# A change to a kernel

A Trainium2 kernel in raw Bass. Each change is traced through the code before it is run; then its result is given, and at the end why.

## The inputs

The reference program's inputs, by name, type and shape:

~~~text
L0_attn_x: float32 [2, 4096, 512]
L0_attn_wq: float32 [512, 512]
L0_attn_wk: float32 [512, 512]
L0_attn_wv: float32 [512, 512]
L0_attn_wo: float32 [512, 512]
L0_attn_wg1: float32 [512, 128]
L0_attn_wg2: float32 [128, 512]
L0_attn_norm_w: float32 [512]
L0_ffn_W_r: float32 [512, 512]
L0_ffn_W_k: float32 [512, 512]
L0_ffn_W_v: float32 [512, 512]
L0_ffn_mu_r: float32 [512]
L0_ffn_mu_k: float32 [512]
L0_c: float32 [2, 512]
L0_wmod: float32 [512, 3072]
~~~

## The kernel

This version passes the check below. Parts that the changes do not touch are left out, as marked.

~~~python
import concourse.bass as bass
from concourse import mybir
from contextlib import ExitStack
F32 = mybir.dt.float32
F32R = mybir.dt.float32r
I32 = mybir.dt.int32
ALU = mybir.AluOpType
ACT = mybir.ActivationFunctionType
P = 128
B, T, E = 2, 4096, 512
H = 4
KT = E // P
TB = 256
NC = TB // P
NB = B * T // TB
BPB = NB // B
G = H * NC
# ... lines 18 to 21 left out
NM = 10
# ... lines 23 to 27 left out
def adaln_kernel(nc, x, wq, wk, wv, wo, wg1, wg2, norm_w, W_r, W_k, W_v, mu_r, mu_k, c, wmod, out):
    xf = x.rearrange("b t e -> (b t) e")
    of = out.rearrange("b t e -> (b t) e")
    x2d = nc.dram_tensor("x2_scratch", (B * T, E), F32, kind="Internal").ap()
    base = nc.sbuf_base + (-nc.sbuf_base) % 64
    def at(name, shape, kb, dt=F32):
        return nc.alloc_sbuf_tensor_at(name, shape, dt, offset=base + int(kb * 1024))
    def sem(ctx, name):
        return ctx.enter_context(nc.semaphore(name))
# ... lines 37 to 39 left out
    with ExitStack() as top:
        bank = [top.enter_context(nc.psum_tensor(f"bank{n}", [P, 512], F32)) for n in range(6)]
# ... lines 42 to 46 left out
        vec = at("vec", [P, (B + 3) * KT], 1)
        scl = [at(f"scl{n}", [P, B, KT], 1.125 + n / 32) for n in range(2)]
        sft = [at(f"sft{n}", [P, B, KT], 1.1875 + n / 32) for n in range(2)]
        mhalf = at("mhalf", [P, NC], 1.25)
        ones = at("ones", [P, P], 1.5)
        gab = at("gab", [P, 2 * B, E], 2)
        xs = at("xs", [P, XS, NC * E], 10)
        xn = at("xn", [P, NC, E], 26)
# ... lines 55 to 60 left out
        W = {}
        for name, kt, n, kb in (("q", KT, E, 30), ("k", KT, E, 46), ("v", KT, E, 62), ("o", KT, E, 78),
                                ("g1", KT, P, 94), ("g2", 1, E, 98)):
            W[name] = [at(f"w{name}_{part}", [P, kt, n], kb + i * kt * n / 256, F32R) for i, part in enumerate(("hi", "lo"))]
        blocks(nc, at, sem, wait, locals())
def chunk(ln, n, ch):
    return ln["xs"][:, n % XS, ch * E:(ch + 1) * E]
def rows(n):
    return slice(n % NB * TB, (n % NB + 1) * TB)
def ln_load(sp, ln, src, n):
    sp.dma_start(ln["xs"][:, n % XS, :].rearrange("p (c e) -> p c e", c=NC),
# ... lines 72 to 77 left out
def ln_var(dve, ln, n):
# ... lines 79 to 83 left out
    dve.tensor_scalar(ln["ve"][:, :], ln["mv"][:, :, 1], EPS, None, ALU.add).then_inc(ln["ve_ready"], 1)
# ... lines 85 to 87 left out
def ln_apply(dve, ln, n):
    dve.wait_ge(ln["rstd"], n + 1)
    for ch in range(NC):
        last = dve.tensor_scalar(ln["xn"][:, ch, :], chunk(ln, n, ch), ln["mv"][:, ch, 0:1], ln["rs"][:, ch:ch + 1],
                                 ALU.subtract, ALU.mult)
# ... lines 93 to 105 left out
def blocks(nc, at, sem, wait, env):
    bank, lbank, ident, mhalf, masks, ident32 = (
        env[n] for n in ("bank", "lbank", "ident", "mhalf", "masks", "ident32"))
    W, gab, scl, sft, xf, x2d, of = (env[n] for n in ("W", "gab", "scl", "sft", "xf", "x2d", "of"))
    ln, xs, xn = (env[n] for n in ("ln", "xs", "xn"))
    mur, muk = (env["vec"][:, (B + n) * KT:(B + n + 1) * KT] for n in (1, 2))
    cT, nw = env["vec"][:, 0:B * KT], env["vec"][:, B * KT:(B + 1) * KT]
    lvl2, wmod, ones = (env[n] for n in ("lvl2", "wmod", "ones"))
    LAST = NB - 1
# ... lines 115 to 121 stand in the diff
        csig = at("csig", [P, B * KT], 134.5)
        csil = at("csil", [P, B, KT], 1.46875)
        mean_m = at("mean_m", [P, P], 135)
        maskf = at("maskf", [P, 5, 64], 136)
        mean_sb = at("mean_sb", [P, E], 146)
        nwm = at("nwm", [P, KT, P], 148)
        diag = [at(f"diag{n}", [P, B * KT, P], kb) for n, kb in enumerate((178, 202))]
        warm = at("warm", [P, 1], 207.4375)
        graw, gmag, gsgn = (at(name, [P, 2 * B * KT], 207.21875 + n / 16) for n, name in enumerate(("graw", "gmag", "gsgn")))
        small_in, vec_turned, vec_sb, sig_ready, silu_ready, const_set, step_pool = (
            sem(ctx, n) for n in ("small_in", "vec_turned", "vec_sb", "sig_ready", "silu_ready", "const_set", "step_pool"))
        mod_in = [sem(ctx, f"mod_in{n}") for n in range(6)]
        w_in, w_hi, w_lo = ({name: sem(ctx, f"w{name}_{what}") for name in w_raw} for what in ("in", "hi_set", "lo_set"))
        mod_cols, mod_set, gates_sb, mag, sgn, floor, gates_set, diag_set, gates_spread, gab_set = (
            sem(ctx, n) for n in ("mod_cols", "mod_set", "gates_sb", "mag", "sgn", "floor", "gates_set", "diag_set", "gates_spread", "gab_set"))
        nwm_set, mean_ready, mean_copied, wo_centred = (
            sem(ctx, n) for n in ("nwm_set", "mean_ready", "mean_copied", "wo_centred"))
        hF = at("hF", [P, KT, TB], 102)
        hT = [at(f"hT_{part}", [P, KT, TB], 106 + 4 * i, F32R) for i, part in enumerate(("hi", "lo"))]
        QX = at("QX", [P, G, QB, 96], 114)
        Q, Qo = (QX[:, :, :, 0:32], QX[:, :, :, 64:96]), (QX[:, :, :, 32:48], QX[:, :, :, 48:64])
        X = QX[:, :, :, 32:64]
        Qf = at("Qf", [P, G, P], 126)
        K = [at(f"K{n}", [P, G, P], 130 + 4 * n) for n in range(2)]
        f = at("f", [P, G, P], 138)
        V = [at(f"V{n}", [P, NC, E], 142 + 4 * n) for n in range(2)]
        og = [at(f"og{n}", [P, NC, E], 150 + 4 * n) for n in range(2)]
        g1 = [at(f"g1_{part}", [P, TB], 158 + i, F32R) for i, part in enumerate(("hi", "lo"))]
        Tot = at("Tot", [P, G * P], 160)
        TS = at("TS", [P, 312], 206)
        twice = at("twice", [P, 2, 16], 207.5, I32)
        T = {2: Tot[:, 0:512], 8: TS[:, 0:128], 32: TS[:, 256:288], 64: TS[:, 288:304], 128: TS[:, 304:312]}
        D = {2: Tot[:, 512:1024], 8: TS[:, 128:256]}
        A = at("A", [P, G, P], 164)
        A32 = at("A32", [P, G, 32], 168)
# ... lines 157 to 161 left out
        S = [at(f"S{n}", [P, H, P], 174 + 2 * n) for n in range(NC)]
        ogT = [at(f"ogT_{part}", [P, NC, KT, P], 178 + 4 * i, F32R) for i, part in enumerate(("hi", "lo"))]
        y = at("y", [P, NC, E], 186)
        raw = {name: at(f"raw_f{name}", [P, KT, E], kb) for name, kb in (("k", 190), ("r", 198), ("v", 190))}
        F = {name: [at(f"f{name}_{part}", [P, KT, E], kb + 8 * i, F32R) for i, part in enumerate(("hi", "lo"))]
             for name, kb in (("k", 30), ("r", 46), ("v", 62))}
# ... lines 168 to 173 left out
        r = at("r", [P, NC, E], 150)
# ... lines 175 to 179 left out
        h_full, q_sig, k_f, v_sb, g1_hi, gate_sb, kt_sb, ogt_hi, merged_act, qf_sb = (
            sem(ctx, n) for n in ("h_full", "q_sig", "k_f", "v_sb", "g1_hi", "gate_sb", "kt_sb", "ogt_hi", "merged_act", "qf_sb"))
        h_hi, q_sb, qodd, f_eq, f_sb, level, merged, g1_lo, ogt_lo, s_mid, s_new, og_sb, sto_s, varo, ve_o, y_sb = (
            sem(ctx, n) for n in ("h_hi", "q_sb", "qodd", "f_eq", "f_sb", "level", "merged", "g1_lo", "ogt_lo",
# ... lines 184 to 186 left out
        raw_in = {name: sem(ctx, f"raw_f{name}_in") for name in "krv"}
# ... lines 188 to 192 left out
        r_gb, x3, x_set, tabs = (sem(ctx, n) for n in ("r_gb", "x3", "x_set", "tabs"))
        def level_bank(idx, par):
            return lbank[(idx + par) % 2]
        def near(par):
            return level_bank(1, par)[:, 0:G * 48].rearrange("p (g t) -> p g t", g=G)
# ... lines 198 to 201 left out
        with nc.Block() as block:
            @block.sync
            def _(sp):
                def store(n):
                    if n < NB:
                        sp.wait_ge(x2_sb, 2 * (n + 1))
                    else:
                        sp.wait_ge(x3, 2 * (n - NB + 1))
                    dst = x2d if n < NB else of
                    sp.dma_start(dst[rows(n), :].rearrange("(c p) e -> p c e", p=P),
                                 xs[:, n % XS, :].rearrange("p (c e) -> p c e", c=NC)).then_inc(x_out[n % 2], 16)
                def store_halves(n):
                    for ch in range(NC):
                        sp.wait_ge(x3, 2 * (n - NB) + ch + 1)
                        sp.dma_start(of[rows(n), :][ch * P:(ch + 1) * P, :], chunk(ln, n, ch)).then_inc(x_out[n % 2], 16)
                def rows_in(dst, src, done):
                    sp.dma_start(dst[:, :, :], src.rearrange("(k p) n -> p k n", p=P)).then_inc(done, 16)
                def mod_load(v):
                    rows_in(mod_raw[v], wmod[:, v * E:(v + 1) * E], mod_in[v])
                sp.dma_start(vrows[0:B * KT, :], env["c"].rearrange("b (k p) -> (b k) p", p=P)).then_inc(small_in, 16)
                sp.dma_start(vrows[(B + 1) * KT:(B + 2) * KT, :], env["mu_r"].rearrange("(k p) -> k p", p=P)).then_inc(small_in, 16)
# ... lines 223 to 241 stand in the diff
                    if n + 2 < 2 * NB:
# ... lines 243 to 248 stand in the diff
                    if n > 0:
                        store(n - 1)
                store(2 * NB - 2)
                store_halves(2 * NB - 1)
                sp.wait_ge(x_out[0], 16 * NB)
                sp.wait_ge(x_out[1], 16 * (NB + 1))
            @block.gpsimd
            def _(pool):
# ... lines 257 to 259 left out
                def add(n, ch):
                    pool.wait_ge(y_sb, 2 * n + ch + 1)
                    dst = chunk(ln, n, ch)
                    pool.tensor_tensor(out=dst, in0=dst, in1=y[:, ch, :], op=ALU.add).then_inc(x2_sb, 1)
                def gate_b(m, ch):
# ... lines 265 to 267 left out
                    pool.tensor_tensor(out=r[:, ch, :], in0=r[:, ch, :], in1=gab[:, m // BPB + B, :], op=ALU.mult).then_inc(r_gb, 1)
                def add3(m, ch):
                    pool.wait_ge(rv, 2 * m + ch + 1)
                    dst = chunk(ln, NB + m, ch)
                    pool.tensor_tensor(out=dst, in0=dst, in1=r[:, ch, :], op=ALU.add).then_inc(x3, 1)
                def attention_body(n):
# ... lines 274 to 276 left out
                    if n > 0:
                        add(n - 1, 0)
                    if n > 0:
                        add(n - 1, 1)
                def crossing():
                    rstd_o(LAST - 1)
                    add(LAST - 1, 0)
                    add(LAST - 1, 1)
# ... lines 285 to 291 left out
                    for ch in range(NC):
                        add(LAST, ch)
# ... lines 294 to 302 left out
                pool.memset(mean_m[:, :], 1.0 / E).then_inc(step_pool, 1)
# ... lines 304 to 310 left out
                pool.tensor_tensor(out=nwm[:, :, :], in0=mean_m[:, :].unsqueeze(1).to_broadcast([P, KT, P]),
                                   in1=nw.unsqueeze(2).to_broadcast([P, KT, P]), op=ALU.mult).then_inc(nwm_set, 1)
# ... lines 313 to 327 left out
            def _(act):
                def h_affine(n):
                    act.wait_ge(h_lo, n) if n > 0 else None
                    for k in range(KT):
# ... lines 332 to 334 left out
                        act.activation(hF[:, k, :], src, ACT.Identity, scale=scl[0][:, n // BPB, k:k + 1],
                                       bias=sft[0][:, n // BPB, k:k + 1]).then_inc(h_full, 1)
                def h2_affine(m, banks):
                    act.wait_ge(halo, m + 1)
                    for k in range(KT):
                        if k % 2 == 0:
                            act.wait_ge(mm["t1"], 2 * (NB + m) + k // 2 + 1)
                        last = act.activation(h2[:, k, 1:TB + 1], banks[k // 2][:, (k % 2) * TB:(k % 2 + 1) * TB], ACT.Identity,
                                              scale=scl[1][:, m // BPB, k:k + 1], bias=sft[1][:, m // BPB, k:k + 1])
# ... lines 344 to 354 left out
                def v_copy(n, par, ch):
                    act.wait_ge(mm["v"], 2 * n + ch + 1)
                    act.copy(V[par][:, ch, :], bank[ch][:, :]).then_inc(v_sb, 1)
                def g1_high(n):
                    act.wait_ge(mm["g1"], n + 1)
                    act.copy(g1[0][:, :], bank[2][:, 0:TB]).then_inc(g1_hi, 1)
# ... lines 361 to 364 left out
                def ogt_high(n, ch):
                    act.wait_ge(mm["t2"], 2 * n + ch + 1)
                    act.copy(ogT[0][:, ch, :, :].rearrange("p k t -> p (k t)"), bank[ch][:, :]).then_inc(ogt_hi, 1)
                def spread_diagonal(n):
                    act.wait_ge(merged, NM * (n + 1))
                    wait(act, mm["o"], 2 * n)
                    for b in range(QB):
                        quad = slice(32 * b, 32 * b + 32)
                        last = act.copy(A[quad, :, quad], A32[quad, :, :])
                    last.then_inc(merged_act, 1)
                def merge_32(n, par):
                    act.wait_ge(mm["lvl"], NL * n + 4)
                    src = level_bank(4, par)[:, 0:G * 16].rearrange("p (g t) -> p g t", t=32)
                    for q in range(2):
                        for o in range(2):
                            tile = slice(64 * q + 32 * o, 64 * q + 32 * o + 32)
                            last = act.copy(A[64 * q:64 * q + 32, o::2, 64 * q + 32:64 * q + 64], src[tile, :, :])
                    last.then_inc(merged_act, 1)
                def q_final(n, par):
                    act.wait_ge(level, NU * n + 4)
                    act.copy(Qf[:, :, 0:64].rearrange("p g (b t) -> p g b t", b=2), Q[par][:, :, 0:2, :]).then_inc(qf_sb, 1)
                def merge_64(n, par):
                    act.wait_ge(mm["lvl"], NL * n + 5)
                    src = level_bank(5, par)[:, 0:G * 32].rearrange("p (g t) -> p g t", t=32)
                    for c in range(2):
                        last = act.copy(A[0:64, :, 64 + 32 * c:96 + 32 * c], src[64 * c:64 * c + 64, :, :])
                    last.then_inc(merged_act, 1)
                def keys_turned(n, ch):
                    act.wait_ge(mm["kt"], kept(n, ch))
                    act.copy(Kt[:, ch, :, :].rearrange("p h t -> p (h t)"), bank[4 + ch][:, :]).then_inc(kt_sb, 1)
                def weight_high(name):
                    act.wait_ge(raw_in[name], 16)
                    act.wait_ge(mm[{"k": "q", "r": "k", "v": "v"}[name]], 2 * NB)
                    act.copy(F[name][0][:, :, :], raw[name][:, :, :]).then_inc(fw_hi[name], 1)
                def high(m, name):
# ... lines 400 to 405 left out
                    act.copy(part[0][:, :, :], full[:, :, :]).then_inc(done, 1)
# ... lines 407 to 415 left out
                def ka_high(m, pair):
# ... lines 417 to 420 left out
                    act.copy(ka[0][:, 2 * pair:2 * pair + 2, :], rl[:, 2 * pair:2 * pair + 2, :]).then_inc(ka_hi, 1)
# ... lines 422 to 425 left out
                def gate_copy(n, src):
                    act.wait_ge(gates_spread, n + 1)
                    act.copy(gab[:, n, :], src[:, :]).then_inc(gab_set, 1)
                def attention_body(n):
# ... lines 430 to 433 left out
                    if n == 0:
                        act.wait_ge(w_lo["v"], 1)
                    for pair in range(2):
                        q_gate(n + 1, 1 - par, pair)
                    k_and_f(n + 1, 1 - par, 0)
# ... lines 439 to 453 stand in the diff
                    q_final(n, par)
                    merge_64(n, par)
                    g1_high(n + 1)
# ... lines 457 to 460 left out
                    for ch in range(NC):
                        gate(n + 1, 1 - par, ch)
                    if n + 2 < NB:
# ... lines 464 to 473 stand in the diff
                    ogt_high(n - 1, 1)
                    high(0, "k")
                    weight_high("v")
# ... lines 477 to 515 left out
                def split_high(name, part, of):
                    act.wait_ge(w_in[name], 16)
                    dst, src = W[name][0], w_raw[name]
                    if of == 2:
                        cols = slice(part * E // 2, (part + 1) * E // 2)
                        act.copy(dst[:, :, cols], src[:, :, cols]).then_inc(w_hi[name], 1)
                    else:
                        act.copy(dst[:, :, :], src[:, :, :]).then_inc(w_hi[name], 1)
                act.dma_start(vrows[B * KT:(B + 1) * KT, :], env["norm_w"].rearrange("(k p) -> k p", p=P)).then_inc(small_in, 16)
                act.dma_start(vrows[(B + 2) * KT:(B + 3) * KT, :], env["mu_k"].rearrange("(k p) -> k p", p=P)).then_inc(small_in, 16)
# ... lines 526 to 529 left out
                act.wait_ge(mod_set, 2)
# ... lines 531 to 549 left out
                act.copy(mean_sb[:, :], lbank[0][:, :]).then_inc(mean_copied, 1)
# ... lines 551 to 557 left out
            def _(dve):
# ... lines 559 to 564 left out
                def q_silu(n, par, pair):
                    dve.wait_ge(q_sig, 2 * n + pair + 1)
                    dst = Q[par][:, 4 * pair:4 * pair + 4, :, :]
                    dve.scalar_tensor_tensor(out=dst, in0=bank[2 + pair][:, :].rearrange("p (g b t) -> p g b t", b=QB, t=32),
                                             scalar=QSCALE, in1=dst,
                                             op0=ALU.mult, op1=ALU.mult).then_inc(q_sb, 1)
                def f_signed(n, par, pair, eq):
                    dve.wait_ge(k_f, 2 * n + pair + 1)
                    dst = f[:, 4 * pair:4 * pair + 4, :].rearrange("p g t -> p (g t)")
                    wait(dve, f_sb, 2 * n + pair)
                    dve.tensor_scalar(eq, dst, 0.5, 2.0, ALU.is_equal, ALU.mult).then_inc(f_eq, 1)
                    dve.wait_ge(f_eq, 2 * n + pair + 1)
                    dve.scalar_tensor_tensor(out=dst, in0=eq, scalar=-1.0, in1=dst,
                                             op0=ALU.add, op1=ALU.mult).then_inc(f_sb, 1)
                def q_odd(n, par):
                    dve.wait_ge(f_sb, 2 * (n + 1))
                    dve.wait_ge(q_sb, 2 * (n + 1))
                    dve.tensor_tensor(out=Qo[par], in0=Q[par][:, :, :, 1::2],
                                      in1=f[:, :, :].rearrange("p g (b t) -> p g b t", b=QB)[:, :, :, 1::2],
                                      op=ALU.mult).then_inc(qodd, 1)
# ... lines 585 to 588 left out
                def ogt_low(n, ch):
                    dve.wait_ge(ogt_hi, 2 * n + ch + 1)
                    dve.tensor_tensor(out=ogT[1][:, ch, :, :].rearrange("p k t -> p (k t)"), in0=bank[ch][:, :],
                                      in1=ogT[0][:, ch, :, :].rearrange("p k t -> p (k t)").bitcast(F32),
                                      op=ALU.subtract).then_inc(ogt_lo, 1)
                def wo_scale(n, ch, src):
# ... lines 595 to 597 left out
                        dve.wait_ge(gab_set, 2)
                    wait(dve, x2_sb, 2 * (n - 1) + ch + 1)
                    dve.scalar_tensor_tensor(out=y[:, ch, :], in0=src[:, :], scalar=rso[:, ch:ch + 1],
                                             in1=gab[:, n // BPB, :],
# ... lines 602 to 614 stand in the diff
                def fours(t):
                    return t.rearrange("p (n four) -> p n four", four=4)
                def spread_over(t, m):
                    return t.rearrange("p (gb n) -> p gb n", gb=G * QB).unsqueeze(3).to_broadcast([P, G * QB, 8 // m, m])
                def quarters(view, m):
                    return view.rearrange("p g b (n four m) -> p (g b) n four m", four=4, m=m)
                def neighbours(n, i):
                    m = PAIRS[i]
# ... lines 623 to 628 stand in the diff
                    dve.wait_ge(level, NU * n + i + 1)
                    dve.tensor_tensor(out=x[:, :, :, 1, :], in0=q[:, :, :, 3, :], in1=spread_over(t[:, :, 2], m), op=ALU.mult)
                    dve.tensor_tensor(out=x[:, :, :, 2, :], in0=q[:, :, :, 2, :], in1=spread_over(t[:, :, 1], m), op=ALU.mult)
                    dve.wait_ge(tabs, 9 * n + 4 * i + 2)
                    dve.tensor_tensor(out=x[:, :, :, 3, :], in0=q[:, :, :, 3, :], in1=spread_over(d[:, :, 1], m), op=ALU.mult
                                      ).then_inc(x_set, 1)
                def joint(n, i):
                    m = PAIRS[i]
                    t, d = fours(T[m]), fours(D[m])
                    dve.wait_ge(x_set, 2 * n + i + 1)
                    dve.tensor_tensor(out=d[:, :, 3], in0=d[:, :, 0], in1=t[:, :, 2], op=ALU.mult).then_inc(tabs, 1)
                    dve.tensor_tensor(out=t[:, :, 1], in0=d[:, :, 1], in1=t[:, :, 3], op=ALU.mult).then_inc(tabs, 1)
                    dve.tensor_tensor(out=T[4 * m], in0=d[:, :, 0], in1=d[:, :, 2], op=ALU.mult).then_inc(tabs, 1)
                def pair_update(n, par, i):
                    m = PAIRS[i]
                    t, d, q, x = fours(T[m]), fours(D[m]), quarters(Q[par], m), quarters(X, m)
                    kk = K[par][:, :, :].rearrange("p g t -> p (g t)").rearrange("p (n four m) -> p n four m", four=4, m=m)
                    dve.wait_ge(mm["lvl"], NL * n + 2 + i)
                    dve.wait_ge(tabs, 9 * n + 4 * i + 5)
                    dve.tensor_tensor(out=q[:, :, :, 1, :], in0=q[:, :, :, 1, :], in1=spread_over(t[:, :, 0], m), op=ALU.mult)
                    dve.tensor_tensor(out=q[:, :, :, 2, :], in0=q[:, :, :, 2, :], in1=spread_over(d[:, :, 0], m), op=ALU.mult)
                    dve.tensor_tensor(out=q[:, :, :, 3, :], in0=q[:, :, :, 3, :], in1=spread_over(d[:, :, 3], m), op=ALU.mult)
                    nb = G * P // (4 * m)
                    for j, u in ((0, t[:, :, 1]), (1, d[:, :, 2]), (2, t[:, :, 3])):
                        last = dve.tensor_tensor(out=kk[:, :, j, :], in0=kk[:, :, j, :], in1=u.unsqueeze(2).to_broadcast([P, nb, m]),
                                                 op=ALU.mult)
                    last.then_inc(level, 1)
                def pair_merge(n, par, i):
                    m = PAIRS[i]
                    first = NM * n + 2 + 4 * i
                    c = 8 // m
                    src = level_bank(2 + i, par)[:, 0:2 * G * 24].rearrange("p (s gn j m) -> p s gn j m", s=2, j=3, m=m)
# ... lines 661 to 664 left out
                    def grouped(v):
                        return v.unsqueeze(1).to_broadcast([P, G, c, m])
                    def over(v):
                        return v.rearrange("p (g n) m -> p g n m", g=G)
                    dve.wait_ge(mm["lvl"], NL * n + 2 + i)
                    dve.wait_ge(merged, first)
                    dve.copy_predicated(over(dst[:, :, 2, :]), grouped(far_m[:, :, 0, :]), over(sq_[:, :, 1, :])).then_inc(merged, 1)
                    dve.copy_predicated(over(dst[:, :, 3, :]), grouped(far_m[:, :, 1, :]), over(sx[:, :, 0, :])).then_inc(merged, 1)
                    dve.copy_predicated(over(dst[:, :, 1, :]), grouped(near_m[:, :, 0, :]), over(sq_[:, :, 0, :]))
                    dve.wait_ge(merged, first + 2)
                    dve.copy_predicated(A32[:, :, :].rearrange("p g (n x) -> p g n x", n=c)[:, :, :, 2 * m:4 * m],
                                        twice[:, i, :].rearrange("p (n x) -> p n x", n=c).unsqueeze(1).to_broadcast([P, G, c, 2 * m]),
                                        src[:, 1 - par, :, 1:3, :].rearrange("p (g n) j m -> p g n (j m)", g=G)).then_inc(merged, 1)
                    dve.wait_ge(merged, first + 3)
                    dve.copy_predicated(over(dst[:, :, 3, :]), grouped(near_m[:, :, 1, :]), over(sq_[:, :, 2, :])).then_inc(merged, 1)
                def level_update(n, par, m, idx):
                    nb = G * P // (2 * m)
                    t = T[m].rearrange("p (n two) -> p n two", two=2)
                    dve.wait_ge(mm["lvl"], NL * n + idx)
                    dve.wait_ge(level, NU * n + idx - 1)
                    if m == 32:
                        dve.wait_ge(tabs, 9 * (n + 1))
                    dve.tensor_tensor(out=T[2 * m], in0=t[:, :, 0], in1=t[:, :, 1], op=ALU.mult)
# ... lines 688 to 690 left out
                    if m == 64:
                        wait(dve, mm["o"], 2 * n)
                        dve.tensor_tensor(out=Qf[:, :, 64:128].rearrange("p g (c t) -> p g c t", c=2), in0=q[:, :, 0, :, :],
                                          in1=t[:, :, 0:1].unsqueeze(2).to_broadcast([P, nb, c, 32]), op=ALU.mult)
                    else:
                        dve.tensor_tensor(out=q[:, :, :, 0, :], in0=q[:, :, :, 0, :],
                                          in1=t[:, :, 0].rearrange("p (g n) -> p g n", g=G).unsqueeze(3).to_broadcast([P, G, 2, 32]),
                                          op=ALU.mult)
                    dve.tensor_tensor(out=k, in0=k, in1=t[:, :, 1:2].to_broadcast([P, nb, m]), op=ALU.mult).then_inc(level, 1)
                def first_merge(n, par):
                    dve.wait_ge(merged, NM * n + 1)
                    dst = A32[:, :, :].rearrange("p g (n two) -> p g n two", two=2)[:, :, :, 1]
                    dve.copy_predicated(dst, masks[:, 0, :].unsqueeze(1).to_broadcast([P, G, 16]), near_odd(par)).then_inc(merged, 1)
                def diagonal(n, par):
                    dve.wait_ge(mm["lvl"], NL * n + 1)
                    wait(dve, merged_act, 3 * (n - 1) + 1)
                    dve.tensor_tensor(out=A32[:, :, :], in0=near_diagonal(par),
                                      in1=ident32[:, :].unsqueeze(1).to_broadcast([P, G, 32]), op=ALU.mult).then_inc(merged, 1)
                def gated_var(n):
# ... lines 710 to 714 left out
                    dve.tensor_scalar(veo[:, :], mvo[:, :, 1], EPS, None, ALU.add).then_inc(ve_o, 1)
                def gated(n, ch):
# ... lines 717 to 719 left out
                    dve.tensor_tensor(out=dst, in0=bank[2][:, :], in1=dst, op=ALU.mult).then_inc(og_sb, 1)
                def gated_stats(n, ch):
                    dve.wait_ge(og_sb, 2 * n + ch + 1)
                    dve.bn_stats(sto[:, ch, :], og[n % 2][:, ch, :]).then_inc(sto_s, 1)
                def state_mid(n):
                    dve.wait_ge(mm["ds"], kept(n, 0))
                    dve.wait_ge(level, NU * (n + 1))
                    tot = T[128].rearrange("p (h c) -> p h c", c=NC)
# ... lines 728 to 731 left out
                    for h in range(H):
                        last = dve.scalar_tensor_tensor(out=S[1][:, h, :], in0=S[0][:, h, :], scalar=tot[:, h, 0:1],
                                                        in1=bank[3][:, h * P:(h + 1) * P], op0=ALU.mult, op1=ALU.add)
                    last.then_inc(s_mid, 1)
                def state_end(n):
                    dve.wait_ge(mm["ds"], kept(n, 1))
                    dve.wait_ge(s_mid, n + 1)
                    tot = T[128].rearrange("p (h c) -> p h c", c=NC)
                    for h in range(H):
                        last = dve.scalar_tensor_tensor(out=S[0][:, h, :], in0=S[1][:, h, :], scalar=tot[:, h, 1:2],
                                                        in1=bank[4][:, h * P:(h + 1) * P], op0=ALU.mult, op1=ALU.add)
                    last.then_inc(s_new, 1)
                def shift(m, name):
# ... lines 745 to 757 left out
                    for k in range(KT):
                        last = dve.scalar_tensor_tensor(out=dst[:, k, :], in0=dd[:, k, :], scalar=mu[:, k:k + 1],
                                                        in1=h2[:, k, 0:TB], op0=ALU.mult, op1=ALU.add)
# ... lines 761 to 772 left out
                def weight_low(name, quarters):
                    hi, lo = F[name]
                    dve.wait_ge(fw_hi[name], 1)
                    for k in quarters:
                        dve.tensor_tensor(out=lo[:, k, :], in0=raw[name][:, k, :], in1=hi[:, k, :].bitcast(F32),
# ... lines 778 to 782 left out
                def gated_v(m, ch):
                    dve.wait_ge(mm["fv"], 2 * m + ch + 1)
                    dve.wait_ge(r_gb, 2 * m + ch + 1)
                    dve.tensor_tensor(out=r[:, ch, :], in0=FV[ch][:, :], in1=r[:, ch, :], op=ALU.mult).then_inc(rv, 1)
                def apply_next(n):
                    dve.wait_ge(mm["t1"], 2 * n)
                    ln_apply(dve, ln, n)
                def mod_columns(n, dst, src, place, added):
                    dve.wait_ge(mod_cols, n + 1)
# ... lines 792 to 803 stand in the diff
                                             op0=ALU.mult, op1=ALU.max).then_inc(mag, 1)
                    dve.tensor_scalar(gsgn[:, :], graw[:, :], 0.0, 2.0, ALU.is_ge, ALU.mult).then_inc(sgn, 1)
                    dve.wait_ge(mag, 1)
                    dve.tensor_scalar(gmag[:, :], gmag[:, :], FLOOR, None, ALU.max).then_inc(floor, 1)
                    dve.wait_ge(sgn, 1)
# ... lines 809 to 814 stand in the diff
                        last = dve.scalar_tensor_tensor(out=w_raw["o"][:, k, :], in0=w_raw["o"][:, k, :], scalar=nw[:, k:k + 1],
                                                        in1=mean_sb[:, :], op0=ALU.mult, op1=ALU.subtract)
                    last.then_inc(wo_centred, 1)
                def spread_ready(v):
                    dve.wait_ge(gates_set, 1)
                    dve.tensor_tensor(out=diag[v][:, :, :], in0=ident[:, :].unsqueeze(1).to_broadcast([P, B * KT, P]),
                                      in1=gmag[:, v * B * KT:(v + 1) * B * KT].unsqueeze(2).to_broadcast([P, B * KT, P]),
                                      op=ALU.mult).then_inc(diag_set, 1)
                def split_low_o(quarters):
                    dve.wait_ge(w_hi["o"], 1)
                    for k in quarters:
                        dve.tensor_tensor(out=W["o"][1][:, k, :], in0=w_raw["o"][:, k, :], in1=W["o"][0][:, k, :].bitcast(F32),
# ... lines 827 to 837 stand in the diff
                        ogt_low(n - 1, 0)
                        ogt_low(n - 1, 1)
                    else:
                        centre_wo()
                    neighbours(n, 1)
                    pair_update(n, par, 0)
                    variants(n, par, 1)
                    pair_merge(n, par, 0)
                    q_silu(n + 1, 1 - par, 0)
                    joint(n, 1)
                    q_silu(n + 1, 1 - par, 1)
# ... lines 849 to 857 stand in the diff
                        weight_low("k", [0])
                    level_update(n, par, 32, 4)
                    f_signed(n + 1, 1 - par, 1, xn[:, 0, :])
                    if n == LAST - 1:
                        weight_low("k", [1])
                    ln_stats(dve, ln, n + 2)
# ... lines 864 to 869 stand in the diff
                        weight_low("k", [2, 3])
                    if n == 0:
                        split_low_o(range(KT))
# ... lines 873 to 881 left out
                    gated_stats(n, 0)
# ... lines 883 to 887 left out
                        weight_low("r", [1, 2])
                    if n > 0:
                        wo_scale(n - 1, 1, bank[1])
# ... lines 891 to 905 stand in the diff
                    ogt_low(n - 1, 1)
                    pair_update(n, par, 0)
                    variants(n, par, 1)
# ... lines 909 to 929 left out
                    gated_stats(n, 0)
# ... lines 931 to 933 left out
                    gated_stats(n, 1)
# ... lines 935 to 969 left out
                def split_low(name, part, of):
                    dve.wait_ge(w_hi[name], part + 1)
                    hi, lo = W[name]
                    cols = slice(part * E // 2, (part + 1) * E // 2) if of == 2 else slice(0, E)
                    dve.tensor_tensor(out=lo[:, :, cols], in0=w_raw[name][:, :, cols], in1=hi[:, :, cols].bitcast(F32),
                                      op=ALU.subtract).then_inc(w_lo[name], 1)
                dve.wait_ge(vec_turned, 1)
                dve.tensor_copy(env["vec"][:, :], bank[5][:, 0:(B + 3) * KT]).then_inc(vec_sb, 1)
                dve.wait_ge(sig_ready, 1)
                dve.tensor_tensor(out=csil[:, :, :].rearrange("p b k -> p (b k)"), in0=cT, in1=csig[:, :],
                                  op=ALU.mult).then_inc(silu_ready, 1)
# ... lines 981 to 983 left out
                mod_columns(0, scl[0], lbank[0], 0, 1.0)
                mod_columns(1, sft[0], lbank[1], 1, 0.0)
# ... lines 986 to 993 left out
                dve.wait_ge(w_hi["g1"], 1)
                dve.tensor_tensor(out=W["g1"][1][:, :, :], in0=w_raw["g1"][:, :, :], in1=W["g1"][0][:, :, :].bitcast(F32),
                                  op=ALU.subtract).then_inc(w_lo["g1"], 1)
                split_low("g2", 0, 1)
                ln_stats(dve, ln, 1)
                ln_var(dve, ln, 1)
# ... lines 1000 to 1005 stand in the diff
                dve.wait_ge(mod_cols, 2)
                dve.memset(A[:, :, :], 0.0)
                dve.wait_ge(step_pool, 5 + 2 * 5)
# ... lines 1009 to 1013 left out
                last.then_inc(mod_set, 1)
                dve.wait_ge(mod_set, 3)
# ... lines 1016 to 1026 left out
            def _(pe):
# ... lines 1028 to 1042 left out
                def rows_of(name, pair, first, key):
                    for o in range(2):
                        h = 2 * pair + o
                        last = product(bank[first + pair][:, o * TB:(o + 1) * TB],
                                       lambda a, s: W[name][a][:, s, h * P:(h + 1) * P], lambda b, s: hT[b][:, s, :], KT)
                    last.then_inc(mm[key], 1)
                def v_rows(ch):
                    product(bank[ch][:, :], lambda a, s: hT[a][:, s, ch * P:(ch + 1) * P],
                            lambda b, s: W["v"][b][:, s, :], KT).then_inc(mm["v"], 1)
                def g1_rows():
                    product(bank[2][:, 0:TB], lambda a, s: W["g1"][a][:, s, :], lambda b, s: hT[b][:, s, :], KT).then_inc(mm["g1"], 1)
                def gate_rows(ch):
                    product(bank[ch][:, :], lambda a, s: g1[a][:, ch * P:(ch + 1) * P],
                            lambda b, s: W["g2"][b][:, s, :], 1).then_inc(mm["gate"], 1)
# ... lines 1057 to 1061 left out
                def wo_rows(n, ch, dst):
                    pe.wait_ge(ogt_lo, 2 * n + ch + 1)
                    product(dst[:, :], lambda a, s: ogT[a][:, ch, s, :],
                            lambda b, s: W["o"][b][:, s, :], KT).then_inc(mm["wo"], 1)
                def spread_gates(v, b, dst):
                    pe.wait_ge(diag_set, v + 1)
                    pe.matmul(dst[:, :], ones[:, :], diag[v][:, b * KT:(b + 1) * KT, :], start=True, stop=True).then_inc(gates_spread, 1)
                def near_scores(n, par):
                    if n == 0:
                        pe.wait_ge(mod_set, 3)
# ... lines 1072 to 1075 left out
                    for g in range(G):
# ... lines 1077 to 1081 left out
                def pair_product(n, par, i):
# ... lines 1083 to 1087 left out
                    else:
                        pe.wait_ge(merged, NM * n + 2)
                    dst = level_bank(2 + i, par)[:, 0:2 * G * 24].rearrange("p (s g t) -> p s g t", s=2, g=G)
                    for g in range(G):
# ... lines 1092 to 1096 left out
                def level_product(n, par, idx):
                    q, k = Q[par], K[par]
                    pe.wait_ge(level, NU * n + idx - 1)
                    pe.wait_ge(merged, NM * n + (6 if idx == 4 else 10))
                    dst = level_bank(idx, par)
                    for g in range(G):
# ... lines 1103 to 1142 left out
                    product(FV[ch][:, :], lambda a, s: ka[a][:, s, ch * P:(ch + 1) * P],
                            lambda b, s: F["v"][b][:, s, :], KT).then_inc(mm["fv"], 1)
                def attention_body(n):
                    par = n % 2
# ... lines 1147 to 1153 stand in the diff
                        pe.wait_ge(h_full, 4 * (n + 2))
                        t2(n - 1, 1 - par, 0)
                        wait(pe, y_sb, 2 * (n - 1))
                        t2(n - 1, 1 - par, 1)
                    pe.wait_ge(h_lo, n + 2)
                    wait(pe, og_sb, 2 * n)
                    rows_of("q", 0, 2, "q")
                    if n == 0:
                        pe.wait_ge(mean_copied, 1)
                    pair_product(n, par, 0)
# ... lines 1164 to 1180 stand in the diff
                        spread_gates(1, n - 1, bank[1])
                    pe.wait_ge(gate_sb, 2 * (n + 1))
# ... lines 1183 to 1190 stand in the diff
                    level_product(n, par, 5)
                    pe.wait_ge(q_sb, 2 * (n + 2))
                    g1_rows()
                    if n > 0:
                        pe.wait_ge(s_mid, n)
                        if n == 1:
                            pe.wait_ge(w_lo["o"], KT)
# ... lines 1198 to 1312 left out
                def mod_product(n, dst):
                    v = MODS[n]
                    pe.wait_ge(mod_in[v], 16)
                    place = n if n < 2 else n - 2
                    for t in range(KT):
                        col = (place * KT + t) * B
                        for k in range(KT):
                            for b in range(QB):
                                quad = slice(32 * b, 32 * b + 32)
                                last = pe.matmul(dst[quad, col:col + B], mod_raw[v][:, k, t * P + 32 * b:t * P + 32 * b + 32],
                                                 csil[:, :, k], start=(k == 0), stop=(k == KT - 1))
                    last.then_inc(mod_cols, 1)
                pe.wait_ge(const_set, 1)
                pe.wait_ge(small_in, 64)
                count = (B + 3) * KT
                pe.transpose(bank[5][:, 0:count], vrows[:, :], ident[0:count, 0:count]).then_inc(vec_turned, 1)
                pe.wait_ge(silu_ready, 1)
                mod_product(0, lbank[0])
                mod_product(1, lbank[1])
                t1(0)
                pe.wait_ge(h_lo, 1)
                for pair in range(2):
                    pe.wait_ge(w_lo["q"], pair + 1)
                    rows_of("q", pair, 2, "q")
                pe.wait_ge(h_full, 4)
                for pair in range(2):
                    pe.wait_ge(w_lo["k"], pair + 1)
                    rows_of("k", pair, 4, "k")
                pe.wait_ge(w_lo["v"], 1)
# ... lines 1342 to 1344 left out
                pe.wait_ge(w_lo["g1"], 1)
# ... lines 1346 to 1349 left out
                pe.wait_ge(mod_set, 2)
                pe.wait_ge(nwm_set, 1)
                pe.wait_ge(w_in["o"], 16)
                for k in range(KT):
                    last = pe.matmul(lbank[0][:, :], nwm[:, k, :], w_raw["o"][:, k, :], start=(k == 0), stop=(k == KT - 1))
                last.then_inc(mean_ready, 1)
                pe.wait_ge(g1_lo, 1)
                pe.wait_ge(w_lo["g2"], 1)
# ... lines 1358 to 1369 left out
def kernel(**inputs):
# ... lines 1371 to 1376 left out
    for name in _INS:
        a = _np.asarray(inputs[name])
        a = _np.ascontiguousarray(a.T if name in _TURNED else a)
        arrays[f"in_{name}"] = a
        args.append(nc.dram_tensor(f"in_{name}", a.shape, _mybir.dt.from_np(a.dtype), kind="ExternalInput").ap())
    args.append(nc.dram_tensor("out_0", (B, T, E), _mybir.dt.float32, kind="ExternalOutput").ap())
# ... lines 1383 to 1385 left out
~~~

## The check

Each version is built for the chip and then run in the instruction-level simulator with its race detector on. The run must end, and the outputs must be finite and agree with the reference within bounds. A version can fail by a data race, a semaphore race, a deadlock, NaN or inf, wrong values, a read of memory that it has not written, or a refusal by the build. The simulator fills memory that was never written with NaN and refuses most reads of bytes that still belong to an earlier tile.

## Change 1, to the kernel above

~~~diff
--- before.py
+++ after.py
@@ -115,7 +115,7 @@
     SA, CA, GA, SB, CB, GB = range(6)
     MODS = (CA, SA, GA, GB, CB, SB)
     with ExitStack() as ctx:
-        mod_raw = {v: at(f"mod_raw{v}", [P, KT, E], kb) for v, kb in ((CA, 78), (SA, 86), (GA, 178), (GB, 186), (CB, 78), (SB, 86))}
+        mod_raw = {v: at(f"mod_raw{v}", [P, KT, E], kb) for v, kb in ((CA, 78), (SA, 86), (GA, 178), (GB, 186), (CB, 190), (SB, 198))}
         w_raw = {"q": at("raw_q", [P, KT, E], 170), "k": at("raw_k", [P, KT, E], 18), "v": at("raw_v", [P, KT, E], 160),
                  "o": at("raw_o", [P, KT, E], 194), "g1": at("raw_g1", [P, KT, P], 202), "g2": at("raw_g2", [P, 1, E], 204)}
         vrows = at("vrows", [(B + 3) * KT, P], 134)
@@ -223,19 +223,20 @@
                 ln_load(sp, ln, xf, 0)
                 mod_load(CA)
                 mod_load(SA)
+                sp.wait_ge(mod_in[CA], 16)
                 rows_in(w_raw["q"], env["wq"], w_in["q"])
+                sp.wait_ge(mod_in[SA], 16)
                 rows_in(w_raw["k"], env["wk"], w_in["k"])
-                sp.wait_ge(mod_cols, 1)
+                sp.wait_ge(w_in["q"], 16)
                 rows_in(w_raw["v"], env["wv"], w_in["v"])
                 rows_in(w_raw["g1"], env["wg1"], w_in["g1"])
                 rows_in(w_raw["g2"], env["wg2"], w_in["g2"])
+                sp.wait_ge(w_in["k"], 16)
                 ln_load(sp, ln, xf, 1)
                 rows_in(w_raw["o"], env["wo"], w_in["o"])
+                sp.wait_ge(w_in["v"], 16)
                 mod_load(GA)
                 mod_load(GB)
-                mod_load(CB)
-                sp.wait_ge(mod_cols, 2)
-                mod_load(SB)
                 for n in range(2 * NB - 1):
                     if n == 0:
                         sp.wait_ge(w_lo["k"], 2)
@@ -243,6 +244,17 @@
                         wait(sp, x_out[n % 2], 16 * (n // 2))
                         sp.wait_ge(ln["stat"], n + 1)
                         ln_load(sp, ln, xf if n + 2 < NB else x2d, n + 2)
+                    if n == 2:
+                        sp.wait_ge(w_lo["o"], KT)
+                        sp.wait_ge(mod_cols, 4)
+                        mod_load(CB)
+                    if n == 3:
+                        sp.wait_ge(gates_spread, 4)
+                        mod_load(SB)
+                    if n == 6:
+                        sp.wait_ge(mod_cols, 6)
+                        for name in "kr":
+                            rows_in(raw[name], env["W_" + name], raw_in[name])
                     if n == LAST - 1:
                         sp.wait_ge(fw_lo["k"], KT)
                         sp.dma_start(raw["v"][:, :, :], env["W_v"].rearrange("(k p) n -> p k n", p=P)).then_inc(raw_in["v"], 16)
@@ -439,15 +451,14 @@
                     if n == LAST - 1:
                         weight_high("k")
                     k_and_f(n + 1, 1 - par, 1)
+                    if n == 0:
+                        act.wait_ge(wo_centred, 1)
+                        act.copy(W["o"][0][:, :, :], w_raw["o"][:, :, :]).then_inc(w_hi["o"], 1)
                     if n in (1, 2):
                         gate_copy(n + 1, bank[1])
                     v_copy(n + 1, 1 - par, 0)
                     spread_diagonal(n)
                     merge_32(n, par)
-                    if n == 0:
-                        act.wait_ge(wo_centred, 1)
-                        act.wait_ge(mod_cols, 6)
-                        act.copy(W["o"][0][:, :, :], w_raw["o"][:, :, :]).then_inc(w_hi["o"], 1)
                     if n == LAST - 1:
                         weight_high("r")
                     v_copy(n + 1, 1 - par, 1)
@@ -464,10 +475,6 @@
                         h_affine(n + 2)
                     if n == 0:
                         gate_copy(1, bank[1])
-                    if n == 2:
-                        for name in "kr":
-                            act.dma_start(raw[name][:, :, :], env["W_" + name].rearrange("(k p) n -> p k n", p=P)
-                                          ).then_inc(raw_in[name], 16)
                 def crossing():
                     n, par = LAST, LAST % 2
                     ogt_high(n - 1, 0)
@@ -602,13 +609,9 @@
                                              op0=ALU.mult, op1=ALU.mult).then_inc(y_sb, 1)
                 def first_update(n, par):
                     dve.wait_ge(mm["lvl"], NL * n + 1)
-                    dve.wait_ge(merged, NM * n + 1)
                     dve.wait_ge(qodd, n + 1)
                     tq, tk = Q[par].rearrange("p g b (n two) -> p g b n two", two=2), K[par][:, :, 0::2]
-                    fe = f[:, :, 0::2]
                     fq = f[:, :, :].rearrange("p g (b t) -> p g b t", b=QB)[:, :, :, 0::2]
-                    dve.tensor_tensor(out=T[2].rearrange("p (g n) -> p g n", g=G), in0=fe, in1=f[:, :, 1::2], op=ALU.mult
-                                      ).then_inc(tabs, 1)
                     dve.tensor_tensor(out=tq[:, :, :, :, 1], in0=Qo[par], in1=fq, op=ALU.mult)
                     dve.tensor_tensor(out=tq[:, :, :, :, 0], in0=tq[:, :, :, :, 0], in1=fq, op=ALU.mult)
                     dve.tensor_tensor(out=tk, in0=tk, in1=f[:, :, 1::2], op=ALU.mult).then_inc(level, 1)
@@ -623,6 +626,11 @@
                     dve.wait_ge(tabs, 9 * n + 4 * i + 1)
                     t, d = fours(T[m]), fours(D[m])
                     dve.tensor_tensor(out=d[:, :, 0:3], in0=t[:, :, 0:3], in1=t[:, :, 1:4], op=ALU.mult).then_inc(tabs, 1)
+                def first_totals(n):
+                    dve.wait_ge(f_sb, 2 * (n + 1))
+                    dve.tensor_tensor(out=T[2].rearrange("p (g n) -> p g n", g=G), in0=f[:, :, 0::2], in1=f[:, :, 1::2], op=ALU.mult
+                                      ).then_inc(tabs, 1)
+                    neighbours(n, 0)
                 def variants(n, par, i):
                     m = PAIRS[i]
                     t, d, q, x = fours(T[m]), fours(D[m]), quarters(Q[par], m), quarters(X, m)
@@ -792,12 +800,10 @@
                     view = src[:, place * KT * B:(place + 1) * KT * B].rearrange("p (t b) -> p b t", b=B)
                     dve.tensor_scalar(dst[:, :, :], view, added, None, ALU.add).then_inc(mod_set, 1)
                 def second_mods():
-                    dve.wait_ge(mod_cols, 6)
-                    dve.tensor_scalar(scl[1][:, :, :], bank[1][:, 16:24].rearrange("p (t b) -> p b t", b=B), 1.0, None, ALU.add)
-                    dve.tensor_copy(sft[1][:, :, :], bank[1][:, 24:32].rearrange("p (t b) -> p b t", b=B))
+                    dve.wait_ge(mod_cols, 4)
                     for v in range(2):
                         last = dve.tensor_copy(graw[:, v * B * KT:(v + 1) * B * KT].rearrange("p (b t) -> p b t", b=B),
-                                               bank[1][:, 8 * v:8 * v + 8].rearrange("p (t b) -> p b t", b=B))
+                                               bank[3][:, 8 * v:8 * v + 8].rearrange("p (t b) -> p b t", b=B))
                     last.then_inc(gates_sb, 1)
                     dve.wait_ge(gates_sb, 1)
                     dve.scalar_tensor_tensor(out=gmag[:, :], in0=graw[:, :], scalar=-1.0, in1=graw[:, :],
@@ -809,6 +815,10 @@
                     dve.wait_ge(floor, 1)
                     dve.scalar_tensor_tensor(out=gmag[:, :], in0=gsgn[:, :], scalar=-1.0, in1=gmag[:, :],
                                              op0=ALU.add, op1=ALU.mult).then_inc(gates_set, 1)
+                def last_mods():
+                    dve.wait_ge(mod_cols, 6)
+                    dve.tensor_scalar(scl[1][:, :, :], bank[1][:, 16:24].rearrange("p (t b) -> p b t", b=B), 1.0, None, ALU.add)
+                    dve.tensor_copy(sft[1][:, :, :], bank[1][:, 24:32].rearrange("p (t b) -> p b t", b=B)).then_inc(mod_set, 1)
                 def centre_wo():
                     dve.wait_ge(mean_copied, 1)
                     for k in range(KT):
@@ -827,11 +837,12 @@
                                           op=ALU.subtract).then_inc(w_lo["o"], 1)
                 def attention_body(n):
                     par = n % 2
+                    first_update(n, par)
+                    variants(n, par, 0)
                     diagonal(n, par)
-                    first_update(n, par)
-                    neighbours(n, 0)
                     first_merge(n, par)
-                    variants(n, par, 0)
+                    if n > 0:
+                        gated_stats(n - 1, 1)
                     joint(n, 0)
                     if n > 0:
                         gated_var(n - 1)
@@ -849,9 +860,10 @@
                     pair_update(n, par, 1)
                     pair_merge(n, par, 1)
                     if n == 0:
-                        dve.wait_ge(mod_cols, 6)
                         second_mods()
                         spread_ready(0)
+                    if n == 5:
+                        last_mods()
                     dve.wait_ge(mm["t1"], 2 * (n + 2))
                     f_signed(n + 1, 1 - par, 0, xn[:, 0, :])
                     if n == LAST - 1:
@@ -864,6 +876,7 @@
                     level_update(n, par, 64, 5)
                     q_odd(n + 1, 1 - par)
                     ln_var(dve, ln, n + 2)
+                    first_totals(n + 1)
                     apply_next(n + 2)
                     g1_low(n + 1)
                     if n == LAST - 1:
@@ -891,15 +904,14 @@
                     if n == LAST - 1:
                         weight_low("r", [3])
                     gated(n, 1)
-                    gated_stats(n, 1)
                 def crossing():
                     n, par = LAST, LAST % 2
+                    first_update(n, par)
+                    variants(n, par, 0)
                     diagonal(n, par)
-                    first_update(n, par)
-                    neighbours(n, 0)
                     first_merge(n, par)
-                    variants(n, par, 0)
                     ogt_low(n - 1, 0)
+                    gated_stats(n - 1, 1)
                     joint(n, 0)
                     gated_var(n - 1)
                     neighbours(n, 1)
@@ -1000,6 +1012,7 @@
                 for pair in range(2):
                     f_signed(0, 0, pair, og[1][:, 0, :])
                 q_odd(0, 0)
+                first_totals(0)
                 dve.wait_ge(mm["t1"], 2)
                 ln_apply(dve, ln, 1)
                 g1_low(0)
@@ -1147,7 +1160,6 @@
                     near_scores(n, par)
                     if n == 0:
                         pe.wait_ge(gate_sb, 2)
-                        mod_product(2, bank[1])
                     if n == 1:
                         pe.wait_ge(gab_set, 2)
                     if n > 0:
@@ -1164,17 +1176,20 @@
                     wait(pe, s_mid, n)
                     rows_of("q", 1, 2, "q")
                     if n == 0:
-                        mod_product(3, bank[1])
+                        mod_product(2, bank[3])
                     if n > 0:
                         pe.wait_ge(s_new, state_news(n - 1))
                         pe.wait_ge(kt_sb, kept_before(n))
                     rows_of("k", 0, 4, "k")
-                    if n == 0:
+                    if n == 5:
+                        pe.wait_ge(ogt_lo, 2 * n)
                         mod_product(4, bank[1])
                     pair_product(n, par, 1)
                     pe.wait_ge(h_full, 4 * (n + 2))
                     rows_of("k", 1, 4, "k")
                     if n == 0:
+                        mod_product(3, bank[3])
+                    if n == 5:
                         mod_product(5, bank[1])
                     if n in (1, 2):
                         pe.wait_ge(ogt_lo, 2 * n)
@@ -1183,8 +1198,8 @@
                     wait(pe, ogt_lo, 2 * n)
                     v_rows(0)
                     level_product(n, par, 4)
-                    if n == 0:
-                        pe.wait_ge(diag_set, 1)
+                    if n == 5:
+                        pe.wait_ge(mod_set, 4)
                     if n in (1, 2):
                         pe.wait_ge(gab_set, n + 2)
                     v_rows(1)
~~~

### Trace

1. Hunks in order.
- 115: `mod_raw[CB]` moves 78→190 KiB and `mod_raw[SB]` 86→198, 8 KiB each.
- 223: SP prologue gains waits on `mod_in`/`w_in`, loses `mod_cols` 1 and 2 and the CB, SB loads.
- 244: SP loads CB at n==2, SB at n==3, and `raw["k"]`, `raw["r"]` at n==6.
- 451: the ACT copy to `W["o"][0]` moves earlier and loses `mod_cols>=6`.
- 475: the ACT DMAs of `raw` k, r are removed.
- 609: `first_update` loses `merged>=NM*n+1` and the `T[2]` product.
- 626: new `first_totals`.
- 800, 815: `second_mods` waits `mod_cols>=4` and reads `bank[3]`; new `last_mods` reads `bank[1]` and increments `mod_set`.
- 837, 904: DVE reorder; `gated_stats(n-1,1)` is deferred one trip.
- 860, 876, 1012: `last_mods` at n==5; `first_totals(n+1)`, `first_totals(0)`.
- 1160 to 1198: PE products 2, 3 go to `bank[3]` at n==0 and 4, 5 to `bank[1]` at n==5; `diag_set>=1` is replaced by `mod_set>=4` at n==5.

2. CB at 190–198 overlaps GB (186–194), `raw_o` (194–202), `y` (186–190 ends at 190: no). The load waits `mod_cols>=4` (GB consumed by product 3) and `w_lo["o"]>=KT` (last DVE read of `raw_o`, behind `w_hi["o"]`). The PE read of `raw_o` precedes product 3 and is behind `mean_copied`. Closed.

3. SB at 198–206 overlaps `raw_o` (to 202), `raw_g1` (202–204), `raw_g2` (204–206) and `diag[1]` (202–206). `gates_spread>=4` covers the last read of `diag[1]` (spreads at n=1, 2 bring it to 4). SP already waited `w_lo["o"]`, which on DVE follows the g1, g2 splits. `raw` k, r at n==6 wait `mod_cols>=6`, after both are read. Do these waits block SP for good? At SP n==6, PE trip 5 needs loads up to block 7 (SP n==5) and stores are issued after; `wo_scale` waits `x2_sb` from Pool, not SP. No cycle.

4. SP prologue. `raw_v` (160–168), `raw_g1`, `raw_g2` lost `mod_cols>=1`. None overlaps CA (78–86), SA (86–94), `csig`, `vrows`. GA 178–186 and GB 186–194 are first writers there; `raw_q` ends at 178. The wait protected no bytes.

5. `W["o"][0]` is 78–86, formerly shared with CB, now only with CA, read by product 0. ACT waits `mod_set>=2` in its prologue, which follows `mod_cols` 1 and 2. Dropping `mod_cols>=6` is covered. `wo_centred` comes from `centre_wo` early in DVE trip 0, whose own wait is only for `mean_copied`; no cycle.

6. `mod_product(2, bank[3])` at n==0 follows `rows_of("q", 1, 2, "q")`, whose destination is `bank[first + pair]` = `bank[3]`, columns 0:512. Product 2 has n=2, `place` = 0, `col = (0*4+t)*2`, so columns 0:8 of `bank[3]`. Those columns hold the q projection of block 1, head 2, tokens 0 to 7.

7. Who still reads that q result? DVE `q_silu(1, 1, 1)` reads `bank[2 + pair]` = `bank[3]` after `q_sig>=2*1+1+1`=4, and `q_sig` comes from ACT `q_gate(1, 1, 1)`, which is left out but by its position follows `mm["q"]`. Is anything between `rows_of("q", 1, ...)` and product 2 waiting for these readers? The printed lines are consecutive: `rows_of("q", 1, 2, "q")`, `if n == 0: mod_product(2, bank[3])`. Inside, the sole wait is `pe.wait_ge(mod_in[v], 16)`, a DMA from the prologue. No wait on `q_sb` or `q_sig` appears; `pe.wait_ge(q_sb, 2 * (n + 2))` comes only later, before `g1_rows`.

8. So the write of product 2 into `bank[3][:, 0:8]` and the read by `q_silu(1, 1, 1)` of the whole bank are unordered in either direction: `q_silu` waits only on `q_sig`, and it precedes `second_mods` (`mod_cols>=4`) in DVE order. Product 3 then writes `bank[3][:, 8:16]` after `pair_product(0, 0, 1)` and `h_full`; `pair_product` has unprinted waits on DVE counters, and `q_silu(1,1,1)` comes after `variants(n, par, 1)`, so these likely do not cover it either. The Trainium skill, page PSUM — Partial Sum Buffer, states that a TensorE write with a VectorE or ScalarE read on one bank and quadrant collides, whatever the columns. The data are also overwritten: eight q columns replaced by gate values, `start=True` at k==0.

9. Could `rows_of("q")` in the body use another bank? The printed call is `rows_of("q", 1, 2, "q")` with `first`=2, pair 1, and `q_silu` reads `bank[2 + pair]`; both give 3. In the passing code product 3 stood at this spot but wrote `bank[1]`. The fault in step 8 stands, at trip 0 on every schedule.

10. Products 4, 5 at n==5 write `bank[1][:, 16:32]` (`place` 2, 3). Earlier readers of `bank[1]` that trip: `ogt_high`/`ogt_low(4, 1)`, covered by `ogt_lo>=10`. `last_mods` reads after `mod_cols>=6`; `v_rows(1)` waits `mod_set>=4` (prologue gives 3, `last_mods` the fourth). Closed. `scl[1]` readers in `h2_affine` run many trips later, behind `t1` chains through DVE.

11. `tabs` count: `first_totals(n)` gives 9n+1, `neighbours(n,0)` 9n+2, `joint` 0 up to 9n+5, `neighbours` 1 gives 9n+6, `joint` 1 up to 9n+9. Order of increments is unchanged. `first_totals(n+1)` writes `T[2]` after `level_update(n, par, 32, 4)` waited `level>=NU*n+3` and `tabs>=9(n+1)`, covering the trip-n readers. `f_sb>=2(n+2)` covers `f`. Closed.

12. `first_update` without `merged`: it writes Q, K after `mm["lvl"]>=NL*n+1`; `diagonal` reads PSUM and writes `A32`, sharing no bytes with it. `variants(n, par, 0)` writes X after `level`, which follows `first_update`'s read of `Qo`. `diagonal` still precedes `first_merge`, which waits `merged>=NM*n+1`.

13. `gated_stats(n-1, 1)` waits `og_sb>=2n` and precedes `gated_var(n-1)`, whose waits are left out. `og[(n-1)%2]` is rewritten by ACT `gate(n+1, ...)` late in trip n, behind PE chains; the exact waits are left out.

14. Removing `diag_set>=1` at n==0: `second_mods` no longer reads `bank[1]`, so `v_rows(1)` is free. It now reads `bank[3]`; the next PE writer there is in left-out lines.

15. Weighing: SBUF moves and counts close. The certain fault is product 2 writing `bank[3]` directly after the q projection, unordered with `q_silu(1,1,1)`. Wrong values would follow, but the race detector is expected to report the PSUM race in trip 0 first.

Verdict before the run: it fails with a data race (chance of passing: 7 in 100).

### Result

The version failed with a data race.

~~~text
PsumBankConflict: PSUM bank conflict (core 0): Activation READ(bank3) and the earlier PE WRITE(bank3) both use PSUM bank 3, partitions 0-31, and nothing orders them: the earlier instruction is PE instruction #412 and engine Activation is only synchronized with PE instructions through #399.
Prior Instruction I-10713 :  PE Matmult out=[dt.float32@bank3_set:[[512, 32], [1, 2]]] in=[dt.float32@csil_92_set+3:[[8, 128], [4, 2]], dt.float32@mod_raw2_80_set+1536:[[2048, 128], [1, 32]]] start_tensor_calc=False stop_tensor_calc=True tile_size=(128, 32) tile_position=(0, 0) 
Current Instruction I-1170 : ACT Activation wait:S[mm_q]>=4 out=[dt.float32@QX_106_set+1600:[[3072, 128], [96, 16], [1, 32]]] in=[dt.float32@bank3_set:[[512, 128], [1, 512]], 0, 1, 0] func=ActivationFunctionType.Sigmoid  update:S[q_sig]++1
~~~

## Trying a fix

Steps 6 to 8 found this fault. The earlier PE write is product 2's matmul into bank3, after #399; the Activation Sigmoid behind mm_q>=4 is the q read. Product 3 shares the slip. Both need q_sb>=4, awaited at product 3's place, where the next k projections are already issued.

~~~diff
--- before.py
+++ after.py
@@ -1176,6 +1176,4 @@
                     wait(pe, s_mid, n)
                     rows_of("q", 1, 2, "q")
-                    if n == 0:
-                        mod_product(2, bank[3])
                     if n > 0:
                         pe.wait_ge(s_new, state_news(n - 1))
@@ -1189,4 +1187,6 @@
                     rows_of("k", 1, 4, "k")
                     if n == 0:
+                        pe.wait_ge(q_sb, 4)
+                        mod_product(2, bank[3])
                         mod_product(3, bank[3])
                     if n == 5:
~~~

q_sb>=4 follows q_silu(1, 1, 1), which waited for q_sig, so both readers are finished. That point on DVE needs only PE work up to pair_product(0, 0, 0), so no cycle shows. Afterwards second_mods reads bank3 before level reaches 4, which level_product(0, 0, 5) awaits; later writers of bank3 are thus ordered. Left over is a hidden second fault, such as first_totals(0) writing Tot at 160 KiB over raw_v, likely after its split. Chance of passing: 80 in 100.

The patched version passed the check.

The run confirms the cause and the added order in the simulator; the patched version was not run on a chip. The patch cures the fault and gives up product 2's place ahead of the k projections. By the printed code the same wait at that place should do too, holding those projections back; no run tested it. The forecast's "only PE work up to pair_product(0, 0, 0)" is false: `q_silu(1, 1, 1)` also needs the later `rows_of("q", 1, 2, "q")`.

## Why change 1 failed

The Trainium skill, page PSUM — Partial Sum Buffer, gives the rule: accesses by two engines that meet on one bank × quadrant collide, and here nothing kept them apart. A chip can be harmed too. The collision raises an error and corrupts reads, and by the code columns 0:8 of the q projection can be overwritten while still needed. Before the change both products wrote `bank[1]`, apart from the q result, and `diag_set>=1` held `v_rows(1)` until they were read.

The trace in hindsight. Steps 6 to 8 decided it. Two side remarks are false, and neither touches the verdict. Step 4 says that the lost `mod_cols>=1` protected no bytes: in the original `sp.wait_ge(mod_cols, 1)` held `mod_load(CB)`, then at 78 KiB, until product 0 had read `mod_raw[CA]` there, and it became free only because CB moved. Step 2 puts the PE read of `raw_o` behind `mean_copied`: that read increments `mean_ready` and comes before `mean_copied`.

Steps 8 and 15 named DVE `q_silu(1, 1, 1)` as the unordered reader. The run met an earlier one, ACT's sigmoid, likely in the left-out `q_gate(1, 1, 1)` of step 7.

Step 8's doubt on product 3 rested on unprinted waits. The patched version puts one wait before both products, so no run tested product 3 alone. Step 13 rested on left-out lines too, and the deferred `gated_stats` stands in the patched version. So does the `bank[3]` read of step 14: on DVE it comes before `level_update(0, 0, 32, 4)`, whose increment `level_product(0, 0, 5)` awaits, so PE writes after that product are ordered behind it.

To carry over. When a matmul's destination moves to another PSUM bank, work out what the new bank still holds for other engines and check that every reader of it in the quadrants written is ordered before the new write (a reader of columns that the write leaves alone may instead be ordered after it), by a direct wait or through a chain of waits. Then check that the bank's next writer in the quadrants read is ordered after the reader of the moved result, or, where it writes other columns only, either before or after that reader.
